# A change to a kernel

A Trainium2 kernel in raw Bass. Each change is traced through the code before it is run; then its result is given, and at the end why.

## The inputs

The reference program's inputs, by name, type and shape:

~~~text
x: float32 [4, 512, 512]
ctx_1024: float32 [4, 512, 256]
g_xattn: float32 [2]
g_ffn: float32 [2]
L0_xattn_in_proj_w: float32 [512, 256]
L0_xattn_conv_w: float32 [512, 4]
L0_xattn_conv_b: float32 [512]
L0_xattn_x_proj_w: float32 [48, 512]
L0_xattn_dt_proj_w: float32 [512, 16]
L0_xattn_dt_proj_b: float32 [512]
L0_xattn_A_log: float32 [512, 16]
L0_xattn_D: float32 [512]
L0_ffn_gate_weight: float32 [16, 512]
L0_ffn_expert_bias: float32 [16]
L0_ffn_gate_proj: float32 [16, 256, 512]
L0_ffn_up_proj: float32 [16, 256, 512]
L0_ffn_down_proj: float32 [16, 512, 256]
L0_ffn_shared_gate: float32 [256, 512]
L0_ffn_shared_up: float32 [256, 512]
L0_ffn_shared_down: float32 [512, 256]
L1_xattn_in_proj_w: float32 [512, 256]
L1_xattn_conv_w: float32 [512, 1, 4]
L1_xattn_conv_b: float32 [512]
L1_xattn_x_proj_w: float32 [48, 512]
L1_xattn_dt_proj_w: float32 [512, 16]
L1_xattn_dt_proj_b: float32 [512]
L1_xattn_A_log: float32 [512, 16]
L1_xattn_D: float32 [512]
L1_ffn_base_w: float32 [512, 512]
L1_ffn_base_b: float32 [512]
L1_ffn_router_w: float32 [8, 512]
L1_ffn_router_b: float32 [8]
L1_ffn_lora_A: float32 [8, 512, 16]
L1_ffn_lora_B: float32 [8, 16, 512]
~~~

## The kernel

This version passes the check below. Parts that the changes do not touch are left out, as marked.

~~~python
from contextlib import ExitStack
import concourse.bass as bass
from concourse import mybir
F32 = mybir.dt.float32
I32 = mybir.dt.int32
U32 = mybir.dt.uint32
ALU = mybir.AluOpType
ACT = mybir.ActivationFunctionType
AX = mybir.AxisListType
P = 128
NB, L, D = 4, 512, 512
DM, NS, DR, DC = 256, 16, 16, 4
ET, QT, KC = D // P, L // P, DM // P
NT = NB * QT
NE, TOPK, NGRP, GKEEP, SCALING = 16, 4, 4, 2, 2.5
GSZ = NE // NGRP
INNER = 256
IT = INNER // P
TILE = 256
# ... lines 20 to 23 left out
WGU = ET * INNER
WPK = 2 * WGU + IT * D
E1, RANK1, LSCALE = 8, 16, 2.0
MR = E1 * RANK1 + E1
EPS = 1e-5
CHC = DC + 3 + NS
C_CB, C_DB, C_D, C_A = DC, DC + 1, DC + 2, DC + 3
# ... lines 31 to 48 left out
def build(nc, t):
    with ExitStack() as ctx:
        def sb(name, shape, dt=F32):
            return ctx.enter_context(nc.sbuf_tensor(name, shape, dt))
        def sem(name):
            return ctx.enter_context(nc.semaphore(name))
        X = sb("x_res", [P, NT, D])
        Y = sb("y_scan", [P, NB, ET, L])
        DEL = sb("delta", [P, 2, ET, L])
        DU = sb("du", [P, 2, ET, L])
        DA = sb("decay", [P, 2, 2, L])
        W = sb("state", [P, 4, 2, L])
        BC = sb("bc_rows", [P, 4, 2, L])
        SW = sb("softplus_tmp", [P, ET, L])
        ZS = sb("z_gate", [P, QT, D])
        YSB = sb("expert_out", [P, RT, D])
        HB = sb("hidden", [P, 2, 2 * TILE])
        MW = sb("expert_w", [P, 2, WPK])
        CTX = sb("ctx_t", [P, KC, L])
        INW = sb("in_w", [P, KC, D])
        XPW = sb("xproj_w", [P, 2, ET, DR + 2 * NS])
        DTW = sb("dt_w", [DR + 2 * NS, D])
        CH = sb("chan", [P, 2, ET, CHC])
        AN = sb("neg_a", [P, 2, ET, NS])
        XDBL = sb("x_dbl", [DR + 2 * NS, L])
        ID = sb("ident", [P, P])
        US = sb("upper", [P, P])
        ON = sb("ones", [P, P])
        TRI = sb("tri", [P, NE, NE])
        GW = sb("router_w", [P, ET, NE])
        EB = sb("expert_bias", [P, NE])
        TG = sb("tanh_gates", [P, 4])
        RB = sb("router1_b", [P, E1])
# ... lines 82 to 87 stand in the diff
        SM = sb("small", [P, 8, QT * NE])
        SLU = sb("slots", [P, TOPK, NT], U32)
        CWK = sb("slot_w", [P, TOPK, NT])
        TE = sb("tile_expert", [P, NTILE], I32)
        def flat(ap):
            return ap.rearrange("p a b -> p (a b)")
        ST = SM[:, 7, 0:QT * 6].rearrange("p (q s) -> p q s", s=6)
        XN, XNT = Y[:, 2], Y[:, 3]
        T1, T2 = flat(ZS[:, 0:2]), flat(ZS[:, 2:4])
        IDX = SEL[:, :, :].rearrange("p t e -> p (t e)")[:, 0:NCH].bitcast(I32)
        FREE = MW[:, 1, 4 * L:]
        COUNT1 = FREE[:, 0:P]
        ROWID, NROWID, NROW1 = FREE[:, P:P + NT], FREE[:, P + NT:P + 2 * NT], FREE[:, P + 2 * NT:P + 2 * NT + PAIRS]
        CHUNK1 = SM[:, 5, 0:PAIRS]
        TAPS = [flat(YSB[:, :, :])[:, i * P:(i + 1) * P] for i in range(RT * D // P)]
        TAPS += [FREE[:, 2 * P + i * P:3 * P + i * P] for i in range(ET * (DC - 1) - len(TAPS))]
        ROWHOT = [v.rearrange("p (c r) -> p c r", r=P) for v in (flat(XN[:, 0:2]), flat(XN[:, 2:4]), T1)]
        CHUNKHOT = [v.rearrange("p (t k j) -> p t k j", k=TOPK, j=NCH) for v in (
            flat(YSB[:, :, :])[:, 0:PPR * NCH], T2[:, 0:PPR * NCH], FREE[:, 2 * L - PPR * NCH:2 * L])]
        XST = flat(ZS[:, RT:QT]).rearrange("p (k r) -> p k r", k=ET)
        HT = HB[:, :, :].rearrange("p s (i r) -> p s i r", i=IT)
        BW = MW[:, 0, 0:ET * D].rearrange("p (k n) -> p k n", k=ET)
        LA = MW[:, 0, ET * D:ET * D + ET * MR].rearrange("p (k n) -> p k n", k=ET)
        LB = MW[:, 1, QT * D:QT * D + D]
        BB = SW[:, 0, :]
        DAS = [DA[:, 0], DA[:, 1]] + [
            MW[:, 1, a * 2 * L:(a + 1) * 2 * L].rearrange("p (m n) -> p m n", m=2) for a in range(2)]
        XN1, XNT1 = [DEL[:, 0], DEL[:, 1]], [DU[:, 0], DU[:, 1]]
        MID, MIDT = BC[:, 0, 0:1].rearrange("p a (q n) -> p (a q) n", q=QT), BC[:, 1, 0]
        PS = ctx.enter_context(nc.psum_tensor("banks", [P, 8, 512], F32))
        PRE = [PS[:, 4], PS[:, 5]]
        AUX = [PS[:, 6], PS[:, 7]]
        INDEX = PRE[1][:, 0:NCH]
        MIDL = [bank[:, 0:2 * MR].rearrange("p (q m) -> p q m", m=MR) for bank in (PRE[0], AUX[0])]
        XT = lambda j: (PS[:, 0:2] if j else PS[:, 4:6]).rearrange("p a (k r) -> p a k r", k=ET // 2)
        GU = lambda j, it: PS[:, it if j else 4 + it]
        bc_d = nc.dram_tensor("bc_d", (STAGES, 2 * NS, L), F32, kind="Internal").ap()
        xn_d = nc.dram_tensor("xn_d", (NB * L, D), F32, kind="Internal").ap()
        ys_d = nc.dram_tensor("ys_d", (NCH * P, D), F32, kind="Internal").ap()
# ... lines 127 to 130 left out
        ld_chan, ld_proj, ld_small, ld_shared = sem("ld_chan"), sem("ld_proj"), sem("ld_small"), sem("ld_shared")
        ld_x = [sem(f"ld_x{b}") for b in range(NB)]
        ld_inw, ld_dtw, ld_ffn1 = sem("ld_inw"), sem("ld_dtw"), sem("ld_ffn1")
        ctx_in, bc_stored = sem("ctx_in"), sem("bc_stored")
        bc_in = [sem(f"bc_in{u}") for u in range(BODY)]
        xn_stored = sem("xn_stored")
        xs_in = [sem(f"xs_in{i}") for i in range(2)]
        tw_in = [sem(f"tw_in{i}") for i in range(2)]
        ys_stored, out_stored = sem("ys_stored"), sem("out_stored")
        gathered = [[sem(f"gathered{i}_{q}") for q in range(QT)] for i in range(2)]
        masks, zeroed, a_ready, tg_ready, counts = sem("masks"), sem("zeroed"), sem("a_ready"), sem("tg_ready"), sem("counts")
        inproj_done, tap_first, conv_step, u_ready = sem("inproj_done"), sem("tap_first"), sem("conv_step"), sem("u_ready")
        taps_ready, conv_done = sem("taps_ready"), sem("conv_done")
        xproj_done, xdbl_ready, dt_done, dt_read = sem("xproj_done"), sem("xdbl_ready"), sem("dt_done"), sem("dt_read")
        e_ready, w1_ready, corr_ready, ln_ready = sem("e_ready"), sem("w1_ready"), sem("corr_ready"), sem("ln_ready")
        relu_added, bias_ready, bias_added = sem("relu_added"), sem("bias_ready"), sem("bias_added")
# ... lines 147 to 152 stand in the diff
        router_done, sc_ready, ranked = sem("router_done"), sem("sc_ready"), sem("ranked")
        counted, counts_read, slots_ready = sem("counted"), sem("counts_read"), sem("slots_ready")
        split_ready, placed, rowhot, chunkhot = sem("split_ready"), sem("placed"), sem("rowhot"), sem("chunkhot")
        indexed, index_ready = sem("indexed"), sem("index_ready")
        shgu_done, shsil_ready, shh_ready, shdown_done, shacc = (
            sem("shgu_done"), sem("shsil_ready"), sem("shh_ready"), sem("shdown_done"), sem("shacc"))
        xt_done, xst_ready, gu_done, sil_ready, h_ready = (
            sem("xt_done"), sem("xst_ready"), sem("gu_done"), sem("sil_ready"), sem("h_ready"))
        hg_ready, y_done, yev, dve_step = sem("hg_ready"), sem("y_done"), sem("yev"), sem("dve_step")
        rows_var, rows_std, rows_zn, rows_z = sem("rows_var"), sem("rows_std"), sem("rows_zn"), sem("rows_z")
        combined, exp_ready, shift_ready = sem("combined"), sem("exp_ready"), sem("shift_ready")
        mid_done, midg_ready, midt_done, midt_ready, ffn_done, x_final = (
            sem("mid_done"), sem("midg_ready"), sem("midt_done"), sem("midt_ready"), sem("ffn_done"), sem("x_final"))
        def pre_bank(s, et):
            return PS[:, et] if s == 0 else PRE[et % 2]
        def dt_bank(s, et):
            return (PRE[0], AUX[0])[et % 2] if s == FIRST_B else pre_bank(s, et)
        def rows_of(j):
            if j % 2 == 0:
                return ZS[:, 0:RT]
            return Y[:, 3, 0:RT] if j < SWAP else CTX[:, :, :]
# ... lines 174 to 186 left out
        def yslot(s):
            return s % 2 if s < NB else s - NB
# ... lines 189 to 419 left out
        def _(act):
# ... lines 421 to 460 left out
            def step_abs_one(s, et):
# ... lines 462 to 468 left out
                bias = CH[:, lay(s), et, C_DB:C_DB + 1]
# ... lines 470 to 497 left out
            def seed_half(s, h):
                act.wait_ge(relu_added, 2 * s + h + 1)
                act.wait_ge(u_ready, ET * (s + 1))
                for et in (2 * h, 2 * h + 1):
                    ins = nc.scalar.activation(Y[:, yslot(s), et, :], DU[:, s % 2, et, :], ACT.Identity,
                                               scale=CH[:, lay(s), et, C_D:C_D + 1])
                ins.then_inc(seed_ready, 1)
            def z_gate(f):
                act.wait_ge(zn_ready, 2 * f + 1)
                z_rows(f, range(QT)).then_inc(zs_ready, 1)
            def z_rows(f, qs):
                b = f % NB
                for q in qs:
                    ins = nc.scalar.activation(ZS[:, q, :], X[:, b * QT + q, :], ACT.Silu, bias=NBI[:, q:q + 1],
                                               scale=RS[:, q:q + 1])
                return ins
            def norm(f, xn):
                act.wait_ge(zn_ready, 2 * f + 2)
# ... lines 516 to 519 left out
            def norm_one(f, xn, q):
                nc.scalar.activation(xn[:, q, :], X[:, (f % NB) * QT + q, :], ACT.Identity, bias=NBI[:, q:q + 1],
                                     scale=RS[:, q:q + 1]).then_inc(xn_ready, 1)
            def rstd(v):
                rstd_log(v)
                rstd_exp(v)
            def rstd_root(v):
                act.wait_ge(var_ready, v + 1)
# ... lines 528 to 534 stand in the diff
            def decay(s, i, c):
                n = da_slots(s, i)
                state, half, _ = place(s, i, c)
                act.wait_ge(scan_done, i * HPT + (HS * s + c + 1 + PRE_SCAN - n))
                for m in range(2):
                    et = 2 * half + m
                    ins = nc.scalar.activation(DAS[c % n][:, m, 1:], DEL[:, s % 2, et, 1:], ACT.Exp,
                                               scale=AN[:, lay(s), et, state:state + 1])
                ins.then_inc(da_ready, 1)
            def keep_half(s):
                act.wait_ge(w_free, HS * s + NS + PRE_W)
                nc.scalar.activation(flat(Y[:, yslot(s), 0:2]), flat(PS[:, 0:2]), ACT.Copy).then_inc(y_half, 1)
            def mark_rows(n):
# ... lines 548 to 552 left out
                for c in range(PPR):
                    at = c % TOPK * NT + PPR // TOPK * n + c // TOPK
                    ins = nc.scalar.activation(hot[:, c, :], COUNT1, ACT.Abs, bias=NROW1[:, at:at + 1])
                ins.then_inc(placed, 1)
                act.wait_ge(placed, n + 1)
                for a in range(PPR // TOPK):
                    g = PPR // TOPK * n + a
                    own = flat(hot[:, TOPK * a:TOPK * a + TOPK, :])
                    ins = nc.scalar.activation(own, own, ACT.Relu, bias=ROWID[:, g:g + 1], scale=NROWID[:, g:g + 1])
# ... lines 562 to 568 left out
            def route_exp(f):
                act.wait_ge(router_done, f + 1)
                nc.scalar.activation(CW[:, f * QT:(f + 1) * QT, :], AUX[0][:, 0:QT * NE].rearrange("p (q e) -> p q e", e=NE),
                                     ACT.Exp, scale=-1.0).then_inc(sc_ready, 1)
            def shared_tanh(b, it):
                act.wait_ge(shgu_done, IT * b + it + 1)
                if b:
                    act.wait_ge(shdown_done, QT * b)
                nc.scalar.activation(HB[:, it, :], AUX[0], ACT.Tanh, scale=0.5).then_inc(shsil_ready, 1)
            def tile_rows(j, h):
# ... lines 579 to 582 left out
                nc.scalar.activation(XST[:, 2 * h:2 * h + 2, 0:n], XT(j)[:, h, :, 0:n], ACT.Copy).then_inc(xst_ready, 1)
            def tile_tanh(j, it):
                act.wait_ge(gu_done, j * 2 + it + 1)
# ... lines 586 to 588 left out
                nc.scalar.activation(HT[:, j % 2, it, 0:n], GU(j, it)[:, 0:n], ACT.Tanh, scale=0.5).then_inc(sil_ready, 1)
            def tile_out(j):
                if j:
                    act.wait_ge(ys_stored, j * 16)
                for r in range(BLOCKS[j]):
                    act.wait_ge(y_done, DONE[j] + r + 1)
                    nc.scalar.activation(YSB[:, r, :], out_bank(j, r), ACT.Copy).then_inc(yev, 1)
            act.wait_ge(ld_chan, 32)
            for layer in range(2):
                nc.scalar.activation(AN[:, layer], CH[:, layer, :, C_A:C_A + NS], ACT.Exp).then_inc(a_ready, 1)
# ... lines 599 to 605 stand in the diff
                silu_one(0, et - 1)
            silu_one(0, ET - 1)
            x_dbl(0)
# ... lines 609 to 615 left out
            for s in range(FIRST_B):
                f, p, g = s - 1, s + 1, s - 2
                act.wait_ge(delta_ready, 2 * s + 1)
                for c in range(HPT):
# ... lines 620 to 623 left out
                        make_taps(0)
                    if s == 0 and c == 5:
                        act.wait_ge(ld_small, 16 * 4)
# ... lines 627 to 632 stand in the diff
                            shared_tanh(g, 1)
                    if c == 3 and f >= 0:
# ... lines 635 to 642 stand in the diff
                    if i == 2:
# ... lines 644 to 653 stand in the diff
                            keep_half(s)
                            step_abs(p, 1)
                        if i == 2 and c == 4:
# ... lines 657 to 675 left out
                seed(p)
                z_gate(s)
            s, f, p = NB, NB - 1, NB + 1
# ... lines 679 to 686 stand in the diff
                    norm_t(f, XNT, (2, 3))
            route_exp(f)
            shared_tanh(f, 0)
# ... lines 690 to 693 left out
                decay(s, 2, c)
            keep_half(s)
            shared_tanh(f, 1)
# ... lines 697 to 702 stand in the diff
            step_exp(p)
            for c in range(4, HPT):
                decay(s, 3, c)
# ... lines 706 to 710 left out
            def tile_turn(s, i, prep):
                p = s + 1
                for u in range(BODY):
# ... lines 714 to 726 left out
                    if s == FIRST_B and n == 0:
                        act.wait_ge(w_free, HS * FIRST_B + PRE_W)
                        nc.scalar.activation(flat(Y[:, 0, 2:4]), flat(PS[:, 0:2]), ACT.Copy).then_inc(y4_ready, 1)
# ... lines 730 to 797 left out
        def _(pe):
# ... lines 799 to 810 left out
            def in_one(s, et):
# ... lines 812 to 815 left out
                for k in range(KC):
                    mm = nc.tensor.matmul(pre_bank(s, et), INW[:, k, et * P:(et + 1) * P], CTX[:, k, :],
                                          start=(k == 0), stop=(k == KC - 1))
                mm.then_inc(inproj_done, 1)
            def conv(s, et):
# ... lines 821 to 824 left out
                for j in range(DC - 1):
                    sh = DC - 1 - j
                    mm = nc.tensor.matmul(bank[:, sh:], TAPS[et * (DC - 1) + j], DEL[:, s % 2, et, 0:L - sh],
# ... lines 828 to 836 left out
            def x_some(s, ets):
                pe.wait_ge(ld_proj, 32)
                for et in ets:
                    pe.wait_ge(u_ready, ET * s + et + 1)
                    mm = nc.tensor.matmul(PRE[0][0:DR + 2 * NS, :], XPW[:, lay(s), et, :], DU[:, s % 2, et, :],
# ... lines 842 to 851 left out
            def dt_one(s, et):
                pe.wait_ge(xdbl_ready, s + 1)
                pe.wait_ge(ld_dtw, 16 * (lay(s) + 1))
                if s == FIRST_B and et == 1:
                    pe.wait_ge(shacc, QT * NB)
# ... lines 857 to 860 left out
            def sum_skip(s, half):
# ... lines 862 to 865 left out
                for m in range(2):
                    nc.tensor.matmul(PS[:, m], ID[:, :], Y[:, yslot(s), 2 * half + m, :], start=True, stop=True)
            def sum_state(s, i, c):
# ... lines 869 to 871 left out
                for m in range(2):
                    mm = nc.tensor.matmul(PS[:, m], ID[:, :], W[:, c % 4, m, :],
                                          start=False, stop=True, skip_group_check=True)
                mm.then_inc(w_free, 1)
            def y_transposes(f, y, lts):
                pe.wait_ge(yg_done, f + 1)
                for lt in lts:
                    if lt >= 2:
                        pe.wait_ge(xacc, QT * f + lt - 1)
# ... lines 881 to 886 stand in the diff
                    if k >= 2:
                        pe.wait_ge(xnt_ready, ET * f + k - 1)
                    for q in range(QT):
                        mm = nc.tensor.transpose(AUX[k % 2][:, q * P:(q + 1) * P], xn[:, q, k * P:(k + 1) * P], ID[:, :])
                    mm.then_inc(xnt_done, 1)
            def row_transposes(f, xn):
                for q in range(QT):
                    pe.wait_ge(xn_ready, QT * f + q + 1)
                    if q >= 2:
                        pe.wait_ge(xnt_ready, ET * f + q - 1)
                    for k in range(ET):
                        mm = nc.tensor.transpose(AUX[q % 2][:, k * P:(k + 1) * P], xn[:, q, k * P:(k + 1) * P], ID[:, :])
                    mm.then_inc(xnt_done, 1)
            def route(f):
                pe.wait_ge(xnt_ready, ET * (f + 1))
                for q in range(QT):
                    for k in range(ET):
                        mm = nc.tensor.matmul(AUX[0][:, q * NE:(q + 1) * NE], XNT[:, k, q * P:(q + 1) * P], GW[:, k, :],
                                              start=(k == 0), stop=(k == ET - 1))
                mm.then_inc(router_done, 1)
            def shared_in(b, it):
                pe.wait_ge(ld_shared, 16)
                if it:
                    pe.wait_ge(shh_ready, IT * b + it)
                else:
                    pe.wait_ge(sc_ready, b + 1)
                for g in range(2):
                    for k in range(ET):
                        at = g * WGU + k * INNER + it * P
                        mm = nc.tensor.matmul(AUX[g], MW[:, 0, at:at + P], XNT[:, k, :], start=(k == 0), stop=(k == ET - 1))
# ... lines 917 to 927 stand in the diff
                if j:
                    pe.wait_ge(h_ready, (j - 1) * 2 + h + 1 + PRE_H)
                for k in range(2):
                    for r in range(BLOCKS[j]):
                        at = (2 * h + k) * P
                        mm = nc.tensor.transpose(XT(j)[:, h, k, r * P:(r + 1) * P], rows_of(j)[:, r, at:at + P], ID[:, :])
                mm.then_inc(xt_done, 1)
            def index_round(n):
                pe.wait_ge(rowhot, n + 1)
                pe.wait_ge(chunkhot, n + 1)
                for c in range(PPR):
                    mm = nc.tensor.matmul(INDEX, ROWHOT[n % 3][:, c, :], CHUNKHOT[n % 3][:, c // TOPK, c % TOPK, :],
                                          start=(n == 0 and c == 0), stop=(n == ROUNDS - 1 and c == PPR - 1))
                mm.then_inc(indexed, 1)
            def tile_in(j):
# ... lines 943 to 945 left out
                for it in range(IT):
                    pe.wait_ge(h_ready, j * 2 + (it - 1 + PRE_H))
                    for g in range(2):
                        for k in range(ET):
                            at = g * WGU + k * INNER + it * P
                            mm = nc.tensor.matmul(GU(j, it)[:, g * TILE:g * TILE + n], MW[:, u % 2, at:at + P],
                                                  XST[:, k, 0:n], start=(k == 0), stop=(k == ET - 1))
                    mm.then_inc(gu_done, 1)
            def tile_out(j, it):
                u = j
                pe.wait_ge(h_ready, j * 2 + (it + 1 + PRE_H))
                for r in range(BLOCKS[j]):
                    if it == 0 and DONE[j] + r >= 2:
                        pe.wait_ge(yev, DONE[j] + r - 1)
                    at = 2 * WGU + it * D
                    mm = nc.tensor.matmul(out_bank(j, r), HT[:, u % 2, it, r * P:(r + 1) * P], MW[:, u % 2, at:at + D],
                                          start=(it == 0), stop=(it == IT - 1))
                    if it == IT - 1:
                        mm.then_inc(y_done, 1)
# ... lines 965 to 972 left out
            for s in range(FIRST_B):
# ... lines 974 to 977 left out
                if f >= 0:
                    pe.wait_ge(yg_done, f + 1)
                sum_skip(s, 0)
                for c in range(HPT):
                    sum_state(s, 0, c)
                    if f < 0 and c in (1, 2):
                        conv(p, c - 1)
# ... lines 985 to 994 stand in the diff
                    if c == 3 and f < 0:
                        in_proj(p, 1)
# ... lines 997 to 1000 left out
                for i in range(1, TURNS - 1):
                    for c in range(HPT):
                        sum_state(s, i, c)
                        if i == 1 and c == 0 and g >= 0:
                            pe.wait_ge(shacc, QT * g + 2)
# ... lines 1006 to 1010 left out
                for c in range(HPT):
                    sum_state(s, TURNS - 1, c)
                    if c == 0 and f >= 0:
                        if g >= 0:
                            pe.wait_ge(shacc, QT * (g + 1))
# ... lines 1016 to 1107 left out
            for b in range(NB + 1):
# ... lines 1109 to 1131 left out
                if b < NB:
# ... lines 1133 to 1135 left out
                    for q in range(QT):
                        pe.wait_ge(xnt_ready, ET * f + q + 1)
                        for k in range(ET):
                            mm = nc.tensor.matmul(MIDL[q // 2][:, q % 2, :], xnt[:, q, k * P:(k + 1) * P], LA[:, k, :],
# ... lines 1140 to 1142 left out
        def _(dve):
            steps = [0]
            def link(ins):
                steps[0] += 1
                ins.then_inc(dve_step, 1)
                dve.wait_ge(dve_step, steps[0])
# ... lines 1149 to 1179 left out
            def first_relu(h):
                sw = two(SW, h)
                dve.wait_ge(corr_ready, h + 1)
                nc.vector.tensor_tensor(sw, sw, two(Y[:, 0], h), ALU.add).then_inc(relu_added, 1)
# ... lines 1184 to 1193 left out
            def step_relu(s, h):
                sw = two(SW, h)
                dve.wait_ge(corr_ready, 2 * s + h + 1)
                nc.vector.tensor_tensor(sw, two(Y[:, yslot(s)], h), sw, ALU.subtract).then_inc(relu_added, 1)
# ... lines 1198 to 1202 left out
            def delta_u(s, h):
                dve.wait_ge(delta_ready, 2 * s + h + 1)
                dve.wait_ge(seed_ready, 2 * s + h + 1)
# ... lines 1206 to 1219 stand in the diff
            def gate_rows(b, lo, hi):
                y = flat(Y[:, b, lo:hi])
                return nc.vector.tensor_tensor(y, y, flat(ZS[:, lo:hi, :]), ALU.mult)
            def gate_halves(f):
                y = Y[:, yslot(f)]
                dve.wait_ge(zs_ready, f + 1)
                dve.wait_ge(y_half, f + 1)
                nc.vector.tensor_tensor(flat(y[:, 2:4]), flat(PS[:, 0:2]), flat(ZS[:, 2:4]), ALU.mult)
                nc.vector.tensor_tensor(flat(y[:, 0:2]), flat(y[:, 0:2]), flat(ZS[:, 0:2]), ALU.mult).then_inc(yg_done, 1)
            def scan_add(f, lts, gate):
                for lt in lts:
                    dve.wait_ge(yt_done, QT * f + lt + 1)
                    xr = X[:, (f % NB) * QT + lt, :]
                    nc.vector.scalar_tensor_tensor(out=xr, in0=AUX[lt % 2], scalar=TG[:, gate:gate + 1], in1=xr, op0=ALU.mult,
# ... lines 1234 to 1239 stand in the diff
                a = s1[:, 0:nq * n * n].rearrange("p (q e f) -> p q e f", q=nq, e=n)
                c = s2[:, 0:nq * n * n].rearrange("p (q e f) -> p q e f", q=nq, e=n)
                other = m.unsqueeze(2).to_broadcast([P, nq, n, n])
# ... lines 1243 to 1247 left out
                link(nc.vector.reduce_sum(out, a, AX.X))
            def route(b0, b1, work, rank1, rank2):
# ... lines 1250 to 1265 left out
                top, lo, hi2 = row(3, gn), row(3, gn, gn), row(3, gn, 2 * gn)
# ... lines 1267 to 1282 left out
                for q in range(nq):
                    ins = nc.vector.max(out=largest[:, q, :], in_=masked[:, q, :])
# ... lines 1285 to 1305 left out
            def slots():
# ... lines 1307 to 1363 left out
                def of_rank(out, v):
# ... lines 1365 to 1368 left out
                    for k in range(TOPK):
                        ins = nc.vector.reduce_sum(out[:, k, :], parts[k], AX.X)
# ... lines 1371 to 1416 left out
            def add_y(s, k):
                dve.wait_ge(mulc_done, HS * s + k + 1 + PRE_MULC)
                dve.wait_ge(w_free, HS * s + k - 1 + PRE_W)
                y = Y[:, yslot(s), 2 * (k % 2):2 * (k % 2) + 2, :]
                nc.vector.tensor_tensor(y, y, W[:, k % 4], ALU.add).then_inc(w_free, 1)
            def tile_hidden(j, it):
                n = P * BLOCKS[j]
                h = HT[:, j % 2, it, 0:n]
                dve.wait_ge(sil_ready, j * 2 + it + 1)
                nc.vector.scalar_tensor_tensor(out=h, in0=h, scalar=1.0, in1=GU(j, it)[:, 0:n], op0=ALU.add,
                                               op1=ALU.mult).then_inc(hg_ready, 1)
                dve.wait_ge(hg_ready, j * 2 + it + 1)
                nc.vector.tensor_tensor(h, h, GU(j, it)[:, TILE:TILE + n], ALU.mult).then_inc(h_ready, 1)
            def shared_hidden(b, it):
                h = HB[:, it, :]
                dve.wait_ge(shsil_ready, IT * b + it + 1)
# ... lines 1433 to 1448 stand in the diff
            link(nc.vector.reduce_sum(SM[:, 0, 0:1], T1[:, 0:P], AX.X))
            link(nc.vector.tensor_scalar(SM[:, 0, 1:2], SM[:, 0, 0:1], -float(P + 1), None, ALU.add))
            link(nc.vector.tensor_scalar(ROWID, COUNT1[:, 0:NT], float(P), SM[:, 0, 1:2], ALU.mult, ALU.add))
# ... lines 1452 to 1461 left out
            for s in range(FIRST_B):
                f, p, g = s - 1, s + 1, s - 2
                if s == 1:
                    dve.wait_ge(tg_ready, 2)
                for c in range(HPT):
# ... lines 1467 to 1471 left out
                    if c == 2 and f >= 0:
                        dve.wait_ge(w_free, HS * s + PRE_W)
# ... lines 1474 to 1494 stand in the diff
                    norm_bias(2 * f + 1)
                for c in range(HPT):
                    unit(s, TURNS - 1, c)
                    if c in (0, 1):
# ... lines 1499 to 1512 stand in the diff
                delta_u(p, 0)
            s, f, p = NB, NB - 1, NB + 1
# ... lines 1515 to 1522 stand in the diff
            shared_hidden(f, 1)
# ... lines 1524 to 1533 stand in the diff
                    step_round(p, 0)
                    step_round(p, 1)
# ... lines 1536 to 1579 left out
            for c in (HPT - 2, HPT - 1):
                w, u = W[:, c % 4], place(s, TURNS - 1, c)[2]
                dve.wait_ge(scan_done, HS * s + (TURNS - 1) * HPT + c + 1 + PRE_SCAN)
                ins = nc.vector.tensor_tensor(w, w, bcast2(BC[:, u, 1, :]), ALU.mult)
# ... lines 1584 to 1589 left out
            def combine_one(b, n, q, k, last):
# ... lines 1591 to 1594 left out
                xr, g = X[:, b * QT + q, :], b * QT + q
# ... lines 1596 to 1608 left out
            def some_variances(qs):
                r = RS[:, qs[0]:qs[-1] + 1]
                for q in qs:
                    ins = nc.vector.bn_aggr(MV[:, q, :], ST[:, q, :])
# ... lines 1613 to 1619 left out
            def tail_stats(b):
                for q in range(QT):
                    ins = nc.vector.bn_stats(ST[:, q, :], X[:, b * QT + q, :])
# ... lines 1623 to 1626 left out
            def lora_logits(b):
                dve.wait_ge(mid_done, b + 1)
                for h in range(2):
                    ins = nc.vector.tensor_tensor(v8(0)[:, 2 * h:2 * h + 2, :], MIDL[h][:, :, E1 * RANK1:],
# ... lines 1631 to 1635 left out
            def lora_shares(b):
                m = SM[:, 2, 0:QT]
                dve.wait_ge(exp_ready, b + 1)
                link(nc.vector.reduce_sum(m, v8(1), AX.X))
                link(nc.vector.reciprocal(m, m))
                link(nc.vector.tensor_tensor(v8(1), v8(1), over_e(m), ALU.mult))
            def lora_gates(b):
# ... lines 1643 to 1646 left out
                link(nc.vector.reduce_sum(m, v8(3), AX.X))
# ... lines 1648 to 1653 left out
                for h in range(2):
                    gates = v8(3)[:, 2 * h:2 * h + 2, :].unsqueeze(3).to_broadcast([P, 2, E1, RANK1])
                    ins = nc.vector.tensor_tensor(by_expert(MID[:, 2 * h:2 * h + 2, :]),
                                                  by_expert(MIDL[h][:, :, 0:E1 * RANK1]), gates, ALU.mult)
                ins.then_inc(midg_ready, 1)
            def lora_add(b):
                dve.wait_ge(bias_added, b + 1)
                for q in range(QT):
                    dve.wait_ge(ffn_done, QT * b + q + 1)
# ... lines 1663 to 1668 stand in the diff
                ins = row_stats(0, q)
                if q >= QT - 2:
                    link(ins)
# ... lines 1672 to 1675 left out
            some_variances((QT - 1,)).then_inc(var_ready, 1)
            for b in range(NB + 1):
# ... lines 1678 to 1682 left out
                if 0 < b < NB:
                    dve.wait_ge(combined, TOPK * QT * (b + 1))
                    dve.wait_ge(xn_ready, QT * f)
# ... lines 1686 to 1688 left out
                if b == 0:
                    dve.wait_ge(std_ready, 2 * f + 1)
                    some_bias((QT - 1,)).then_inc(zn_ready, 1)
# ... lines 1692 to 1755 left out
~~~

## The check

Each version is built for the chip and then run in the instruction-level simulator with its race detector on. The run must end, and the outputs must be finite and agree with the reference within bounds. A version can fail by a data race, a semaphore race, a deadlock, NaN or inf, wrong values, a read of memory that it has not written, or a refusal by the build. The simulator fills memory that was never written with NaN and refuses most reads of bytes that still belong to an earlier tile. The race detector takes semaphore waits and drains, with what follows from them, as order. Queue order serves between TensorE's matmuls and transposes, except in the row-tile case below; on another engine it does not order a compute instruction's write after an earlier compute instruction's read, whatever the distance. It also counts as data races, when nothing orders them, two engines on one PSUM bank and 32-partition quadrant, reads included; two matmuls from different row tiles of one tiling mode into one bank and quadrant; and two Pool instructions in which different Q7 cores both read or both write the same 16 partitions, the cores being counted from each operand's start partition. A wait on an engine's compute instruction covers its earlier compute instructions. Most reads of SBUF or PSUM bytes last written under another tensor's name are refused, padding included.

## Change 1, to the kernel above

~~~diff
--- before.py
+++ after.py
@@ -82,6 +82,10 @@
         MV = sb("mean_var", [P, QT, 2])
         RS = sb("rstd", [P, QT])
         NBI = sb("neg_mean_rstd", [P, QT])
+        NMEAN = sb("neg_mean", [P, 2, QT])
+        SQ = sb("square_sum", [P, 2, QT])
+        EPSC = sb("eps", [P, 1])
+        GID = sb("gate_ident", [P, P])
         RK = sb("rank", [P, NT, NE])
         CW = sb("route_w", [P, NT, NE])
         SEL = sb("selected", [P, NT, NE])
@@ -147,6 +151,8 @@
         delta_ready, seed_ready, du_ready = sem("delta_ready"), sem("seed_ready"), sem("du_ready")
         da_ready, mulb_done, scan_done = sem("da_ready"), sem("mulb_done"), sem("scan_done")
         mulc_done, w_free, y_half, y4_ready = sem("mulc_done"), sem("w_free"), sem("y_half"), sem("y4_ready")
+        summed, mean_ready, rows_mean = sem("summed"), sem("mean_ready"), sem("rows_mean")
+        gid_ready, shw_ready = sem("gid_ready"), sem("shw_ready")
         var_ready, std_step, std_ready, zn_ready, zs_ready = sem("var_ready"), sem("std_step"), sem("std_ready"), sem("zn_ready"), sem("zs_ready")
         yg_done, yt_done, xacc = sem("yg_done"), sem("yt_done"), sem("xacc")
         xn_ready, xnt_done, xnt_ready = sem("xn_ready"), sem("xnt_done"), sem("xnt_ready")
@@ -528,7 +534,44 @@
                 nc.scalar.activation(RS[:, :], RS[:, :], ACT.Sqrt).then_inc(std_ready, 1)
             def rstd_log(v):
                 act.wait_ge(var_ready, v + 1)
-                nc.scalar.activation(RS[:, :], RS[:, :], ACT.Ln).then_inc(std_step, 1)
+                nc.scalar.activation(RS[:, :], SQ[:, v % 2, :], ACT.Ln, scale=1.0 / D, bias=EPSC[:, :]).then_inc(std_step, 1)
+            means = [0]
+            def mean(v, lo, hi):
+                means[0] += 1
+                act.wait_ge(summed, means[0])
+                m = NMEAN[:, v % 2, lo:hi]
+                nc.scalar.activation(m, m, ACT.Copy, scale=-1.0 / D).then_inc(mean_ready, 1)
+            def squares(v, b, qs):
+                act.wait_ge(mean_ready, means[0])
+                for q in qs:
+                    ins = nc.scalar.activation(ZS[:, 0, :], X[:, b * QT + q, :], ACT.Square, bias=NMEAN[:, v % 2, q:q + 1],
+                                               accum_out=SQ[:, v % 2, q:q + 1])
+                if q == QT - 1:
+                    ins.then_inc(var_ready, 1)
+            def input_sums(s, qs):
+                act.wait_ge(ld_x[s], 16)
+                for q in qs:
+                    ins = nc.scalar.activation(ZS[:, 0, :], X[:, s * QT + q, :], ACT.Copy, accum_out=NMEAN[:, 0, q:q + 1])
+                if q == QT - 1:
+                    ins.then_inc(summed, 1)
+            def scan_rows(f, lts):
+                for lt in lts:
+                    act.wait_ge(yt_done, QT * f + lt + 1)
+                    nc.scalar.activation(X[:, f * QT + lt, :], AUX[lt % 2], ACT.Copy,
+                                         accum_out=NMEAN[:, 1, lt:lt + 1]).then_inc(xacc, 1)
+                act.wait_ge(xacc, QT * f + lt + 1)
+                m = NMEAN[:, 1, lts[0]:lts[-1] + 1]
+                nc.scalar.activation(m, m, ACT.Copy, scale=-1.0 / D).then_inc(rows_mean, 1)
+                act.wait_ge(rows_mean, 2 * f + lts[-1] // 2 + 1)
+                for lt in lts:
+                    ins = nc.scalar.activation(ZS[:, 0, :], X[:, f * QT + lt, :], ACT.Square, bias=NMEAN[:, 1, lt:lt + 1],
+                                               accum_out=SQ[:, 1, lt:lt + 1])
+                if lt == QT - 1:
+                    ins.then_inc(var_ready, 1)
+            def shared_rows(b, qs):
+                for q in qs:
+                    act.wait_ge(shdown_done, QT * b + q + 1)
+                    nc.scalar.activation(X[:, b * QT + q, :], AUX[q % 2], ACT.Copy).then_inc(shacc, 1)
             def rstd_exp(v):
                 act.wait_ge(std_step, v + 1)
                 nc.scalar.activation(RS[:, :], RS[:, :], ACT.Exp, scale=-0.5).then_inc(std_ready, 1)
@@ -599,7 +642,7 @@
             act.wait_ge(a_ready, 2)
             nc.scalar.activation(AN[:, :, :, :], AN[:, :, :, :], ACT.Copy, scale=-1.0).then_inc(a_ready, 1)
             act.wait_ge(a_ready, 3)
-            act.wait_ge(zeroed, 4)
+            act.wait_ge(zeroed, 5)
             conv_tap_one(0, 0)
             for et in range(1, ET):
                 conv_tap_one(0, et)
@@ -627,6 +670,7 @@
                         nc.scalar.activation(TG[:, :], TG[:, :], ACT.Tanh).then_inc(tg_ready, 1)
                         act.wait_ge(tg_ready, 1)
                         nc.scalar.activation(TG[:, 2:3], TG[:, 2:3], ACT.Copy, scale=0.5).then_inc(tg_ready, 1)
+                        nc.scalar.activation(GID[:, :], ID[:, :], ACT.Copy, scale=TG[:, 0:1]).then_inc(gid_ready, 1)
                     if c == 1:
                         conv_tap(p, 0)
                         if g >= 0:
@@ -635,8 +679,12 @@
                         silu_pair(p, 0)
                     if c == 5 and f < 0:
                         silu_pair(p, 0)
+                    if c == 5 and f >= 0:
+                        scan_rows(f, (0, 1))
                     if c == (5 if f >= 0 else 6):
                         conv_tap(p, 1)
+                    if c == 7 and f >= 0:
+                        scan_rows(f, (2, 3))
                 if s == NB:
                     break
                 for i in range(1, TURNS - 1):
@@ -644,10 +692,26 @@
                         act.wait_ge(delta_ready, 2 * (s + 1))
                     for c in range(HPT):
                         decay(s, i, c)
+                        if i == 1 and c == 0 and g >= 0:
+                            shared_rows(g, (0, 1))
                         if i == 1 and c == 1:
                             silu_pair(p, 1)
+                        if i == 1 and c == 3 and g >= 0:
+                            shared_rows(g, (2, 3))
                         if i == 1 and c == 5:
                             x_dbl(p)
+                        if s == 0 and i == 1 and c == 6:
+                            act.wait_ge(ld_shared, 16)
+                            act.wait_ge(tg_ready, 2)
+                            nc.scalar.activation(MW[:, 0, 2 * WGU:], MW[:, 0, 2 * WGU:], ACT.Copy,
+                                                 scale=TG[:, 2:3]).then_inc(shw_ready, 1)
+                        if i == 2 and c in (0, 2):
+                            input_sums(s, (c, c + 1))
+                        if i == 2 and c == 5:
+                            mean(2 * s, 0, QT)
+                            squares(2 * s, s, (0, 1))
+                        if i == 2 and c == 6:
+                            squares(2 * s, s, (2, 3))
                         if i == 2 and c == 1:
                             step_abs(p, 0)
                         if i == 2 and c == 3:
@@ -679,8 +743,12 @@
             rstd(2 * f + 1)
             for c in range(HPT):
                 decay(s, 1, c)
+                if c == 0:
+                    shared_rows(f - 1, (0, 1))
                 if c == 1:
                     norm(f, XN)
+                if c == 2:
+                    shared_rows(f - 1, (2, 3))
                 if c == 3:
                     norm_t(f, XNT, (0, 1))
                 if c == 4:
@@ -697,6 +765,8 @@
             for c in range(HPT):
                 mark_rows(c)
                 decay(s, 2 + (c + 4) // HPT, (c + 4) % HPT)
+                if c in (0, 2):
+                    shared_rows(f, (c, c + 1))
                 if c == 5:
                     step_abs(p, 0)
             step_abs(p, 1)
@@ -881,6 +951,18 @@
                     for et in range(ET):
                         mm = nc.tensor.transpose(AUX[lt % 2][:, et * P:(et + 1) * P], y[:, et, lt * P:(lt + 1) * P], ID[:, :])
                     mm.then_inc(yt_done, 1)
+            def scan_transposes(f, y, lts):
+                pe.wait_ge(yg_done, f + 1)
+                pe.wait_ge(gid_ready, 1)
+                pe.wait_ge(ld_x[f], 16)
+                for lt in lts:
+                    if lt >= 2:
+                        pe.wait_ge(xacc, QT * f + lt - 1)
+                    nc.tensor.matmul(AUX[lt % 2], ID[:, :], X[:, f * QT + lt, :], start=True, stop=True)
+                    for et in range(ET):
+                        mm = nc.tensor.matmul(AUX[lt % 2][:, et * P:(et + 1) * P], y[:, et, lt * P:(lt + 1) * P], GID[:, :],
+                                              start=False, stop=True, skip_group_check=True)
+                    mm.then_inc(yt_done, 1)
             def norm_transposes(f, xn, ks):
                 pe.wait_ge(xn_ready, QT * (f + 1))
                 for k in ks:
@@ -917,11 +999,13 @@
                 mm.then_inc(shgu_done, 1)
             def shared_out(b, qs):
                 pe.wait_ge(shh_ready, IT * (b + 1))
+                pe.wait_ge(shw_ready, 1)
                 for q in qs:
+                    nc.tensor.matmul(AUX[q % 2], ID[:, :], X[:, b * QT + q, :], start=True, stop=False)
                     for it in range(IT):
                         at = 2 * WGU + it * D
                         mm = nc.tensor.matmul(AUX[q % 2], HB[:, it, q * P:(q + 1) * P], MW[:, 0, at:at + D],
-                                              start=(it == 0), stop=(it == IT - 1))
+                                              start=False, stop=(it == IT - 1))
                     mm.then_inc(shdown_done, 1)
             def tile_transposes(j, h):
                 pe.wait_ge(xs_in[j % 2], rows_in(j))
@@ -985,10 +1069,10 @@
                     if c == 0 and f >= 0:
                         if g >= 0:
                             pe.wait_ge(shh_ready, IT * (g + 1))
-                        y_transposes(f, Y[:, yslot(f)], (0, 1))
+                        scan_transposes(f, Y[:, yslot(f)], (0, 1))
                     if c == 1 and f >= 0:
                         in_proj(p, 1)
-                        y_transposes(f, Y[:, yslot(f)], (2, 3))
+                        scan_transposes(f, Y[:, yslot(f)], (2, 3))
                     if c == 3 and g >= 0:
                         pe.wait_ge(xacc, QT * (f + 1))
                         shared_out(g, (0, 1))
@@ -1206,14 +1290,6 @@
                 dve.wait_ge(xproj_done, s + 1)
                 du = flat(DU[:, s % 2, 2 * h:2 * h + 2])
                 nc.vector.tensor_tensor(du, du, flat(DEL[:, s % 2, 2 * h:2 * h + 2]), ALU.mult).then_inc(du_ready, 1)
-            def stats(b):
-                for q in range(QT):
-                    ins = nc.vector.bn_stats(ST[:, q, :], X[:, b * QT + q, :])
-                link(ins)
-                for q in range(QT):
-                    ins = nc.vector.bn_aggr(MV[:, q, :], ST[:, q, :])
-                link(ins)
-                nc.vector.tensor_scalar(RS[:, :], MV[:, :, 1], EPS, None, ALU.add).then_inc(var_ready, 1)
             def scan_gate(f, y, src):
                 dve.wait_ge(zs_ready, f + 1)
                 nc.vector.tensor_tensor(flat(y), src, flat(ZS[:, :, :]), ALU.mult).then_inc(yg_done, 1)
@@ -1234,6 +1310,9 @@
                                                    op1=ALU.add).then_inc(xacc, 1)
             def norm_bias(v):
                 dve.wait_ge(std_ready, v + 1)
+                if v < 2 * NB:
+                    nc.vector.tensor_tensor(NBI[:, :], NMEAN[:, v % 2, :], RS[:, :], ALU.mult).then_inc(zn_ready, 1)
+                    return
                 nc.vector.scalar_tensor_tensor(out=NBI[:, :], in0=MV[:, :, 0], scalar=-1.0, in1=RS[:, :], op0=ALU.mult,
                                                op1=ALU.mult).then_inc(zn_ready, 1)
             def rank_of(out, m, n, tri, s1, s2, nq=QT):
@@ -1433,16 +1512,11 @@
                 link(nc.vector.scalar_tensor_tensor(out=h, in0=h, scalar=1.0, in1=AUX[0], op0=ALU.add,
                                                     op1=ALU.mult))
                 nc.vector.tensor_tensor(h, h, AUX[1], ALU.mult).then_inc(shh_ready, 1)
-            def shared_add(b, qs):
-                for q in qs:
-                    dve.wait_ge(shdown_done, QT * b + q + 1)
-                    xr = X[:, b * QT + q, :]
-                    nc.vector.scalar_tensor_tensor(out=xr, in0=AUX[q % 2], scalar=TG[:, 2:3], in1=xr, op0=ALU.mult,
-                                                   op1=ALU.add).then_inc(shacc, 1)
             dve.sem_inc(scan_done, PRE_SCAN)
             dve.sem_inc(h_ready, PRE_H)
             for da in DAS:
                 nc.vector.memset(da, 0.0).then_inc(zeroed, 1)
+            nc.vector.memset(EPSC[:, :], EPS).then_inc(zeroed, 1)
             dve.wait_ge(masks, 6)
             link(nc.vector.tensor_tensor_scan(COUNT1, ON[:, :], ON[:, :], 0.0, ALU.mult, ALU.add))
             link(nc.vector.tensor_tensor(T1[:, 0:P], ID[:, :], COUNT1, ALU.mult))
@@ -1474,21 +1548,11 @@
                         gate_halves(f)
                     if c == 3 and g >= 0:
                         shared_hidden(g, 1)
-                    if c == 4 and f >= 0:
-                        scan_add(f, (0, 1), 0)
-                    if c == 5 and f >= 0:
-                        scan_add(f, (2, 3), 0)
-                        dve.wait_ge(xacc, QT * (f + 1))
-                        stats(f)
-                    if c == 7 and g >= 0:
-                        shared_add(g, (0, 1))
                 if s == NB:
                     break
                 for i in range(1, TURNS - 1):
                     for c in range(HPT):
                         unit(s, i, c)
-                        if i == 1 and c == 2 and g >= 0:
-                            shared_add(g, (2, 3))
                         if i == 2 and c in (6, 7):
                             step_round(p, c - 6)
                 if f >= 0:
@@ -1499,14 +1563,11 @@
                         step_relu(p, c)
                     if c in (6, 7):
                         step_sum(p, c - 6)
-                    if c == 3:
-                        dve.wait_ge(ld_x[s], 16)
-                        if s:
-                            dve.wait_ge(xn_ready, QT * s)
-                        stats(s)
                     if c == 5 and s == NB - 1:
                         route(0, s, flat(ZS[:, 0:3]), ZS[:, 3, 0:L // 2], ZS[:, 3, L // 2:])
                     if c == 6:
+                        if s:
+                            dve.wait_ge(xn_ready, QT * s)
                         norm_bias(2 * s)
                     if c == 6 and f >= 0:
                         shared_hidden(f, 0)
@@ -1515,8 +1576,6 @@
             norm_bias(2 * f + 1)
             for c in range(HPT):
                 unit(s, 1, c)
-                if c == 2:
-                    shared_add(f - 1, (2, 3))
             route(f, s, flat(SM[:, :, :]), T1, T2)
             shared_hidden(f, 0)
             slots()
@@ -1524,10 +1583,6 @@
             for c in range(HPT):
                 unit(s, 2, c)
                 mark_chunks(c)
-                if c == 0:
-                    shared_add(f, (0, 1))
-                if c == 2:
-                    shared_add(f, (2, 3))
             for c in range(HPT):
                 unit(s, 3, c)
                 if c == 4:
@@ -1663,6 +1718,7 @@
                     xr = X[:, b * QT + q, :]
                     nc.vector.scalar_tensor_tensor(out=xr, in0=PS[:, q], scalar=TG[:, 3:4], in1=xr, op0=ALU.mult,
                                                    op1=ALU.add).then_inc(x_final, 1)
+            dve.wait_ge(shacc, QT * NB)
             for q in range(QT):
                 for k in range(TOPK):
                     combine_one(0, TOPK * q + k, q, k, 1)
~~~

### Trace

1. Hunks in order.
- Allocations: NMEAN, SQ, EPSC, GID in SBUF; seven bytes-small rows plus one 512 B row.
- Semaphores: summed, mean_ready, rows_mean, gid_ready, shw_ready.
- ACT helpers: `rstd_log` reads SQ and EPSC; new mean, squares, input_sums, scan_rows, shared_rows use ZS[:,0], X, AUX, var_ready, xacc, shacc.
- ACT start: zeroed 4 becomes 5. ACT stage 0: GID is made. ACT turns 0 to 2: new calls, plus scaling of MW[:,0,2*WGU:]. ACT stage NB: shared_rows.
- PE: scan_transposes; shared_out adds X through ID.
- DVE: stats and shared_add removed; norm_bias has a branch; EPSC memset; the xn_ready wait moves to c == 6; a shacc wait precedes the tail.

2. Does SBUF hold it? Bytes per partition: X 32768, Y 32768, DEL 16384, DU 16384, DA 8192, W 16384, BC 16384, SW 8192, ZS 8192 give 155648. YSB (RT = TILE/P = 2 taken) 4096, HB 4096, MW 2·3072·4 = 24576, CTX 4096, INW 4096 give 196608. XPW 1536, DTW 2048, CH 736, AN 512, XDBL 2048, masks 1536, TRI 1024, GW 256, EB 64, TG 16, RB 32 give 206416. MV, RS, NBI 64; RK, CW, SEL 3072; SM 2048; SLU and CWK 512 give 212112. TE depends on unseen NTILE; at most 32+15 tiles gives 188, so 212300. New: 32+32+4+512 = 580, so 212880. The Trainium skill's SBUF page gives about 208 KiB = 212992. Padding small rows to 32 B adds about 80, giving about 212960. It fits by a few dozen bytes.

3. zeroed: DAS has four entries, and EPSC adds a fifth, matching `act.wait_ge(zeroed, 5)`. The wait also orders EPSC before every Ln.

4. GID reads TG[:,0:1] after `act.wait_ge(tg_ready, 1)`. ID is a mask. The preceding decays wait on scan_done, which DVE raises only after `dve.wait_ge(masks, 6)`. PE waits gid_ready 1. Ordered.

5. Arithmetic of scan_transposes: `ID.T @ X` with start=True covers the whole bank. Then y.T @ GID with start=False lands on set bits and accumulates, giving X + g·yᵀ. The PSUM page states this for bits set by the first matmul. GID scales by contraction row, and TG serves as a per-partition broadcast gate, as it did for the old scalar. shared_out does the same; MW's down weights are scaled by TG[:,2:3] after tg_ready 2, so the 0.5 is included once. PE waits shw_ready 1.

6. AUX banks: lt=2 waits xacc 4f+1 and lt=3 waits 4f+2, now raised by ACT's Copy. shared_out(g,(0,1)) waits xacc 4(f+1); its second half waits shacc 4g+2. One bank holds 512 fp32. No conflict shows.

7. Can PE block ACT's later progress? PE stops at c = 1 after `sum_state(s, 0, 1)` for xacc 4f+1, which ACT raises after decay(s,0,5). With four decay slots that decay needs scan 1. W has four slots, and slots for c up to 5 need only sums 0 and 1. In_proj(p,1) stands before the transposes, so conv_tap(p,1) is served.

8. PE at c = 3 waits xacc 4(f+1), now raised after ACT decay 7. That needs scan 3 at n = 4, and DVE reaches unit 5 with PE at sum 1, as the old scan_add at c == 5 already demanded. ACT also does silu_pair(p,0) at c = 3, which needs conv of the first pair. For f >= 0 that call lies in lines left out (974 to 977 or 997 to 1000). If it were after the PE wait at c = 3 a cycle would exist; the printed lines do not show one.

9. shared_rows(g,(0,1)) at ACT turn 1 c 0 needs shdown_done from PE turn 0 c 3. PE turn 1 c 0 waits shacc 4g+2 only after its own sum, and decay(s,1,0) precedes. Rows 2 and 3 come at c 3, before turn 3's wait shacc 4(g+1). Stage NB uses c 0 and c 2, before norm_t. No cycle.

10. var_ready counts: stage 0 gives 1 by squares. Stage 1 gives 2 by scan_rows(0) and 3 by squares(2). Stage 4 gives 8 by scan_rows(3). Waits are v+1, which match. DVE's tail adds follow norm_bias(7), which waited on ACT. rows_mean: lts (0,1) wait 2f+1, (2,3) wait 2f+2. summed and mean_ready advance once per stage.

11. X on ACT: write after the z_rows(f) read. zs_ready f+1 goes to DVE, then yg_done, PE, yt_done, and ACT waits for that. The Square reads after xacc 4f+lt+1 with lt the last of the pair. X for shared_rows: norm reads reach PE through xn_ready and xnt. Closed. The tail's DVE use follows shacc 16.

12. ZS[:,0] as a discard area: DVE's gate_halves read precedes yg_done, so scan_rows is after it. In stage s, turn 2, ZS holds nothing live until z_gate(s). route at s = 3, turn 3, writes ZS after unit consumed da_ready from decays behind the squares. z_gate comes after zn_ready. Two Squares or two Copies in a row do both write ZS[:,0] on ACT with no wait between: a write after a write. Nothing reads the result, and the ScalarE queue is strict FIFO by the Trainium skill's PSUM page. The check names write after earlier read as unordered on ACT; here neither access reads ZS. This remains a residual doubt.

13. NMEAN and SQ reuse: SQ[:,v%2] is read by Ln, and rstd_exp waits std_step, so the next squares are ordered. NMEAN[:,0] is read by norm_bias(2s), and z_gate waits its zn_ready. NMEAN[:,1] likewise through norm's wait. The Square's bias reads are covered by var_ready.

14. RS: rstd_log(2s) writes RS after norm(f) read it on ACT. var_ready 2s+1 now comes from turn 2, so it no longer covers norm(f), which follows norm_bias(2f+1) after turn 2. An order exists if norm_t(f) stands between: norm_transposes waits `xn_ready, QT * (f + 1)` and norm_t needs its xnt_done. Stage NB shows norm at c 1 and norm_t at c 3. The placement for earlier stages is left out (657 to 675). NBI is protected by the moved `dve.wait_ge(xn_ready, QT * s)`.

15. Operands: Copy with a [P,1] scale, Square with pointer bias and accumulator output are within what the ScalarE page lists; EPSC is a [P,1] bias. The tail's v >= 8 keeps MV in norm_bias; rstd_root keeps RS.

16. Weighing: no printed line yields a certain failure. The riskiest new access is the ACT write of RS at rstd_log(2s), closed by norm_t's xnt_done if placed as in stage NB; next are the repeated ZS[:,0] writes and the few bytes left in SBUF. The forecast is a pass, with a data race as the main alternative.

Verdict before the run: it passes the check (chance of passing: 66 in 100).

### Result

The version was refused by the build.

~~~text
AssertionError: ran out of SBUF while allocating tensor tile_expert (dt.int32[128, 47]); need 188B, have 64B (base=229280, top=229344)
  line 1810, in kernel: build(nc, t)
  line 95, in build: TE = sb("tile_expert", [P, NTILE], I32)
  line 52, in sb: return ctx.enter_context(nc.sbuf_tensor(name, shape, dt))
~~~

## Trying a fix

The message puts the shortage at `TE`: 229344 - 229280 = 64 bytes per partition remain, while `[P, NTILE]` with 47 int32 needs 188, so 124 are missing. The change sets it off with 580 bytes before `TE`: `NMEAN` 32, `SQ` 32, `EPSC` 4 and `GID` 512. Step 2 totalled these but judged that they fit. Even dropping the three small tensors, 96 bytes if `EPSC` is padded to 32, falls short; `GID` has to move. `FREE` has 1024 columns. `NROW1` ends by 224, the last four `TAPS` fill 256 to 767, and only the third `CHUNKHOT` view reaches columns 768 to 895. It is written by stage NB's `mark_chunks`, after `norm_bias(2 * f + 1)`, whose `std_ready` follows `var_ready` and the last `yt_done`. `GID` is then dead.

~~~diff
--- before.py
+++ after.py
@@ -86,5 +86,4 @@
         SQ = sb("square_sum", [P, 2, QT])
         EPSC = sb("eps", [P, 1])
-        GID = sb("gate_ident", [P, P])
         RK = sb("rank", [P, NT, NE])
         CW = sb("route_w", [P, NT, NE])
@@ -102,4 +101,5 @@
         FREE = MW[:, 1, 4 * L:]
         COUNT1 = FREE[:, 0:P]
+        GID = FREE[:, 6 * P:7 * P]
         ROWID, NROWID, NROW1 = FREE[:, P:P + NT], FREE[:, P + NT:P + 2 * NT], FREE[:, P + 2 * NT:P + 2 * NT + PAIRS]
         CHUNK1 = SM[:, 5, 0:PAIRS]
~~~

Removing the 512-byte allocation turns a shortage of 124 bytes into a surplus of 388, so `TE` fits. The view keeps the shape of `GID`, and printed uses of its columns come after its last read. The new risk is a left-out use of those columns. The larger risk is a race or deadlock which the refusal hid, notably the reuse of `RS` or the moved waits around `scan_rows`. The odds are a little better than even. Chance of passing: 60 in 100.

The patched version failed with a data race.

~~~text
RaceCondition: Single-core race (core 0)
WRITE(z_gate) without proper synchronization with prior op WRITE(z_gate) which is Activation instruction #94, but this WRITE is only synchronized with Activation instructions through #85.
Prior Instruction I-2767 : ACT Activation wait:S[ld_x0]>=16 out=[dt.float32@z_gate_set:[[2048, 128], [1, 512]], dt.float32@neg_mean_set:[[8, 128], [1, 1]]] in=[dt.float32@x_res_set:[[8192, 128], [1, 512]], 0, 1, 0] func=ActivationFunctionType.Copy 
Current Instruction I-2768 : ACT Activation out=[dt.float32@z_gate_set:[[2048, 128], [1, 512]], dt.float32@neg_mean_set+1:[[8, 128], [1, 1]]] in=[dt.float32@x_res_set+512:[[8192, 128], [1, 512]], 0, 1, 0] func=ActivationFunctionType.Copy 
~~~

### A second try, on top of the first

The first try cured the allocation; the hidden fault now shows. I-2767 and I-2768 are the first two Copies of `input_sums(0, (0, 1))`: both write `ZS[:, 0, :]`, and the second is ordered only behind Activation #85, not #94. Step 12 left this as a doubt. Both Square loops repeat the slip. Row q per block removes overlap inside each pass. Between passes, `summed` and `mean_ready` order Copies before Squares. `da_ready` and `scan_done` of turn 1 order the scan Squares before the next Copies, and `zn_ready` precedes `z_gate`. A missing wait may also threaten `RS`: with the old `xn_ready` wait moved behind `std_ready`, `rstd_log(2 * s)` overwrites what `norm(f)` reads, unordered unless `norm_t(f)` stands between. The old wait shows that this norm comes first, so ACT can wait for `xn_ready` itself.

~~~diff
--- before.py
+++ after.py
@@ -535,4 +535,6 @@
             def rstd_log(v):
                 act.wait_ge(var_ready, v + 1)
+                if v and v % 2 == 0:
+                    act.wait_ge(xn_ready, QT * (v // 2))
                 nc.scalar.activation(RS[:, :], SQ[:, v % 2, :], ACT.Ln, scale=1.0 / D, bias=EPSC[:, :]).then_inc(std_step, 1)
             means = [0]
@@ -545,5 +547,5 @@
                 act.wait_ge(mean_ready, means[0])
                 for q in qs:
-                    ins = nc.scalar.activation(ZS[:, 0, :], X[:, b * QT + q, :], ACT.Square, bias=NMEAN[:, v % 2, q:q + 1],
+                    ins = nc.scalar.activation(ZS[:, q, :], X[:, b * QT + q, :], ACT.Square, bias=NMEAN[:, v % 2, q:q + 1],
                                                accum_out=SQ[:, v % 2, q:q + 1])
                 if q == QT - 1:
@@ -552,5 +554,5 @@
                 act.wait_ge(ld_x[s], 16)
                 for q in qs:
-                    ins = nc.scalar.activation(ZS[:, 0, :], X[:, s * QT + q, :], ACT.Copy, accum_out=NMEAN[:, 0, q:q + 1])
+                    ins = nc.scalar.activation(ZS[:, q, :], X[:, s * QT + q, :], ACT.Copy, accum_out=NMEAN[:, 0, q:q + 1])
                 if q == QT - 1:
                     ins.then_inc(summed, 1)
@@ -565,5 +567,5 @@
                 act.wait_ge(rows_mean, 2 * f + lts[-1] // 2 + 1)
                 for lt in lts:
-                    ins = nc.scalar.activation(ZS[:, 0, :], X[:, f * QT + lt, :], ACT.Square, bias=NMEAN[:, 1, lt:lt + 1],
+                    ins = nc.scalar.activation(ZS[:, lt, :], X[:, f * QT + lt, :], ACT.Square, bias=NMEAN[:, 1, lt:lt + 1],
                                                accum_out=SQ[:, 1, lt:lt + 1])
                 if lt == QT - 1:
~~~

The four discard rows are disjoint, and every reuse of a row lies behind a semaphore wait. No space is added. The new ACT wait counts increments that earlier ACT instructions make, so it should not block. What remains is the later program, which the run has not reached: a left-out use of `ZS` rows 1 to 3, a bank or deadlock fault around `scan_rows` and `shared_rows`, or a wrong value. A pass is somewhat likelier than not. Chance of passing: 62 in 100.

The patched version passed the check.

The run confirms both cures for the check; the patched version was not run on a chip. It gives up no part of the change. A wait between the writes to `ZS[:, 0, :]` would also serve. The `xn_ready` hunk is untested alone; its threat rests on left-out lines. "GID has to move" is too strong: with those 96 bytes saved, one tensor for `RS` and `NBI` would save 32 more, 128 against the 124 missing. "only the third `CHUNKHOT` view" is false: odd tiles' expert weights in `MW[:, 1]` also cover those columns. "moved behind `std_ready`" is false: the wait precedes `norm_bias`, but no longer precedes `var_ready`.

## Why change 1 failed

The builder's allocator decides the first fault: a named tensor must fit in what is left of each partition, padding and held-back bytes included. Before the change about 672 B stood free at the same request, enough for `TE`.

The second fault rests on the check's rule that semaphore waits and drains make order; queue order serves between TensorE instructions, except across row tiles. The run shows that it does not serve for these two successive ScalarE writes to the same bytes. Before the change the printed `z_rows` wrote a different row for each q, behind `zn_ready`, and `stats` ran on the Vector engine without touching `ZS`.

On a chip. The build refuses this version, so no program exists and nothing reaches a chip.

The trace in hindsight. Step 2 reached the right place and closed it wrongly. Its sum of 212880 B is correct on recount, but with its own padding it came to 212960 against 212992, a margin of 32 B, and it wrote "It fits by a few dozen bytes."

That assumed that the whole 208 KiB belongs to the kernel's named tensors. The Trainium skill's SBUF page calls that figure approximate, so it cannot carry such a margin. Beside a 512 B `GID`, refusal should have been the leading forecast; step 16 mentioned "the few bytes left in SBUF" but named a data race as the main alternative.

Step 1's "seven bytes-small rows" is wrong: three small tensors and one 512 B tensor are added.

Step 12 named the repeated writes to `ZS[:,0]`, then leaned on the FIFO queue and on the fact that neither access reads `ZS`. The first try's run reported exactly these writes as a race. The doubt was right: a discarded result is still a write, and the check wants a semaphore wait or a drain to order two of them on ScalarE. No printed line reads the discarded rows, so the separate rows change no value that the printed code uses.

Step 4 says that DVE raises `scan_done` only after `dve.wait_ge(masks, 6)`. That overlooks `dve.sem_inc(scan_done, PRE_SCAN)`, which stands before that wait; only counts above `PRE_SCAN` carry the order.

To carry over. When a change adds named SBUF tensors to a nearly full raw kernel, add up padded bytes per partition and treat a margin of some tens of bytes under 208 KiB as a likely refusal, because the builder may hold back small amounts besides the 16 KiB scratch. Treat a discard area like any other output: two ScalarE writes to it need a semaphore wait or a drain that orders them, or separate bytes.
